# A change to a kernel

A Trainium2 kernel in raw Bass. Each change is traced through the code before it is run; then its result is given, and at the end why.

## The inputs

From the reference program:

~~~python
kernel_name = 'mk_seq_preln_d1_jaxref_r8_d9fec9'
~~~

The reference program's inputs, by name, type and shape:

~~~text
L0_attn_x: float32 [4, 1024, 128]
L0_attn_w_in: float32 [128, 128]
L0_attn_b_in: float32 [128]
L0_attn_conv_w: float32 [128, 128, 3]
L0_attn_conv_b: float32 [128]
L0_attn_A_log: float32 [128, 16]
L0_attn_D: float32 [128]
L0_attn_w_B: float32 [16, 128]
L0_attn_b_B: float32 [16]
L0_attn_w_C: float32 [16, 128]
L0_attn_b_C: float32 [16]
L0_attn_w_d1: float32 [8, 128]
L0_attn_b_d1: float32 [8]
L0_attn_w_d2: float32 [128, 8]
L0_attn_b_d2: float32 [128]
L0_attn_w_out: float32 [128, 128]
L0_attn_b_out: float32 [128]
L0_ffn_positions: int32 [128]
L0_ffn_theta: float32 [32]
L0_ffn_gamma1: float32 [128]
L0_ffn_gamma2: float32 [128]
L0_ffn_q_w: float32 [128, 1024]
L0_ffn_q_b: float32 [1024]
L0_ffn_k_w: float32 [128, 1024]
L0_ffn_k_b: float32 [1024]
L0_ffn_v_w: float32 [128, 1024]
L0_ffn_v_b: float32 [1024]
L0_ffn_o_w: float32 [1024, 128]
L0_ffn_o_b: float32 [128]
L0_ffn_router_w: float32 [128, 31]
L0_ffn_router_b: float32 [31]
L0_ffn_sh_w1: float32 [128, 128]
L0_ffn_sh_b1: float32 [128]
L0_ffn_sh_w2: float32 [128, 128]
L0_ffn_sh_b2: float32 [128]
L0_ffn_re_w1: float32 [31, 128, 128]
L0_ffn_re_b1: float32 [31, 128]
L0_ffn_re_w2: float32 [31, 128, 128]
L0_ffn_re_b2: float32 [31, 128]
~~~

## The kernel

This version passes the check below. Parts that the changes do not touch are left out, as marked.

~~~python
from contextlib import ExitStack
import numpy as np
import concourse.bass as bass
from concourse import mybir
ALU = mybir.AluOpType
ACT = mybir.ActivationFunctionType
AX_X = mybir.AxisListType.X
F32 = mybir.dt.float32
F32R = mybir.dt.float32r
BF16 = mybir.dt.bfloat16
P = 128
BATCH, SEQ, DM = 4, 1024, 128
TILES = SEQ // P
HALF = 512
HALVES = SEQ // HALF
TPH = HALF // P
STATES = 16
DT_RANK = 8
HEADS, HD = 16, 64
PAIRS = HEADS // 2
EXPERTS = 32
ROUTED = 31
TOP = 3
SLOTS = 4
SPLITS = PAIRS + 1
UNITS = EXPERTS * HALVES
HG_BUFS = 4
DOWN_LAG = 3
EPS = 1e-5
SCALE = HD ** -0.5
MASKED = -1e30
HIGHEST = 3e38
ENGINES = 5
C_B_IN, C_CONV_B, C_B_D1, C_B_D2, C_D, C_THETA, C_SIGN = range(7)
C_ALOG = 7
C_B1 = C_ALOG + STATES
C_QK = C_B1 + EXPERTS
NCOLS = C_QK + 4 * PAIRS
TWO_PI_A = 6.28125
TWO_PI_B = float(np.float32(np.round((2 * np.pi - TWO_PI_A) * 2.0 ** 17) / 2.0 ** 17))
TWO_PI_C = float(np.float32(2 * np.pi - TWO_PI_A - TWO_PI_B))
ROUNDER = float(1.5 * 2 ** 23)
PI_BELOW = 3.1415925
QUARTER = P // 4
UNITS_A = 2 * TILES
GROUPS = 2 * TILES + TILES
def unit(t):
    return t // 2, t % 2
def width(t):
    return P * (t // 2 + 1)
def cuts(t):
    w = width(t)
    return [(k, min(k + HALF, w)) for k in range(0, w, HALF)]
def group_at(t):
    return t if t < TILES else TILES + 2 * (t - TILES)
PT_STEP = (TPH - 1, TILES - 1)
PT_BLOCKS = tuple(PT_STEP[c] * (TPH - 1) + TPH * (c + 1) for c in range(HALVES))
PV_ALL = TPH + TILES
PV_FIRST = (0, TPH)
def pv_place(c, j):
    first = max(j - TPH * c, 0)
    at = PT_STEP[c] * first + j
    return slice(at, PT_STEP[c] * (TPH - 1) + j + 1, PT_STEP[c]), P * first
X_ALL = 14 * PAIRS
X_PAIR = 14
PROLOGUE_BANK = (7, 4, 5, 6)
V_AT = (9, 11)
SPREAD_AT, OUTPUT_AT = (12, 8), (14, 10)
NORM_AT = (0, 1, 2, 4, 6)
SUM_SLOT = 3
HIGH_AT = {5: (0, 0), 6: (0, 1), 9: (1, 0), 10: (1, 1)}
LOW_AT = {7: 0, 8: 1}
def x_at(p, kind, k, first, last):
    base = X_PAIR * p + 8
    if kind == "proj":
        return base + k + (2 if first else 0)
    if kind == "old":
        return base + (k if last else (8, 10)[k])
    if kind == "vals":
        return base + (11 if k else 10 if first else 9)
    return base + k + (2 if last else 12)
def program(nc, ins, out):
    with ExitStack() as ctx:
        def sb(name, shape, dt=F32, where=None):
            return (where or ctx).enter_context(nc.sbuf_tensor(name, shape, dt))
        def sem(name):
            return ctx.enter_context(nc.semaphore(name))
        ident = sb("ident", [P, P])
        row_masks = sb("row_masks", [P, HALF], BF16)
        fold32 = sb("fold32", [96, 32])
        fold = sb("fold", [96, 32], BF16)
        mean_of = sb("mean_of", [P, P])
# ... lines 93 to 170 left out
        row_sums = sb("row_sums", [P, UNITS_A], F32, a_ctx)
        inverse = sb("inverse", [P, UNITS_A], F32, a_ctx)
        inverse_wide = sb("inverse_wide", [P, HALF], F32, a_ctx)
# ... lines 174 to 211 left out
        ps = ctx.enter_context(nc.psum_tensor("ps", [P, 8, HALF], F32))
        def banks(a, n=2):
            return ps[:, a:a + n, :].rearrange("p a n -> p (a n)")
        T_BANK = 4
        CTX_BANK, X_BANK = 6, 7
        passed, part_done, weights_in = sem("passed"), sem("part_done"), sem("weights_in")
# ... lines 218 to 234 left out
        w_pair_high_ready, w_pair_split = sem("w_pair_high_ready"), sem("w_pair_split")
        x_out, x_taken = sem("x_out"), sem("x_taken")
        roped_ready, high_a, high_p = sem("roped_ready"), sem("high_a"), sem("high_p")
        low_p, low_d = sem("low_p"), sem("low_d")
        s_out, s_masked, least_ready, e_done = sem("s_out"), sem("s_masked"), sem("least_ready"), sem("e_done")
        t_out, t_taken = sem("t_out"), sem("t_taken")
        pv_out, inverted, inv_ready, ctx_ready = sem("pv_out"), sem("inverted"), sem("inv_ready"), sem("ctx_ready")
        acc_ready, resid_ready = sem("acc_ready"), sem("resid_ready")
        w12_in = [sem(f"w12_in{i}") for i in range(SLOTS)]
        router_out, aff_asked, aff_ready = sem("router_out"), sem("aff_asked"), sem("aff_ready")
        hid_out, hid_ready, gate_out, hg_ready, down_done = (
            sem("hid_out"), sem("hid_ready"), sem("gate_out"), sem("hg_ready"), sem("down_done"))
        an_split, hg_high_ready, hg_low_ready = sem("an_split"), sem("hg_high_ready"), sem("hg_low_ready")
        w12_high_ready, w12_split = sem("w12_high_ready"), sem("w12_split")
        gates_ready, g3_ready = sem("gates_ready"), sem("g3_ready")
        moe_taken, y_stored = sem("moe_taken"), sem("y_stored")
        DOWN_FREE = HALVES * SLOTS
        CREDITS = [(y_stored, 16), (a_taken, 2), (v_taken, 2), (scanned, 2), (bx_ready, 1),
                   (cs_used, 2), (c_taken, 1), (cs_ready, 2),
                   (e_done, 2), (t_taken, 2), (pv_out, PV_ALL), (inv_ready, 2), (ctx_ready, 1),
                   (high_a, 4), (high_p, 2), (low_p, 2), (low_d, 2), (roped_ready, 2),
                   (hid_ready, 2), (hg_ready, 2), (hg_low_ready, HG_BUFS), (down_done, DOWN_FREE)]
        block = ctx.enter_context(nc.Block())
        class Steps:
            def __init__(self, eng, s, base=0):
                self.eng, self.s, self.base, self.n = eng, s, base, 0
            def did(self, made):
                made.then_inc(self.s, 1)
                self.n += 1
            def wait(self):
                self.eng.wait_ge(self.s, self.base + self.n)
            def link(self, made):
                self.did(made)
                self.wait()
        PARTS, V_ANGLES, V_FIRST, V_STEPS, V_OUTS, A_OUTS, A_STEPS = 3, 14, 23, 118, 6, 20, 7
        GATE_BANK = 6
        def part_end(eng, k):
            eng.sem_inc(passed, 1)
            eng.drain().then_inc(part_done, 1)
            eng.wait_ge(part_done, ENGINES * k)
            eng.sem_inc(passed, 1)
        R_CONV, R_GATED, R_BOTH, R_NEXT, R_NEXT_ALL, R_OUT = range(6)
        RSTDS = 6
        def root_at(b, k):
            return 2 + b * RSTDS + k + 1
        def both(t):
            return t.rearrange("p i d -> p (i d)")
# ... lines 282 to 290 left out
        ALL_IN = 16 * len(loads)
        first_loads = [(cols[:, :], ins["cols"]), (pos[:, :], ins["c_pos"].broadcast_to((P, SEQ)))]
        @block.sync
        def _(sp):
            def load_x(i):
                sp.dma_start(xin[:, :, :], ins["x"][bass.ds(i, 1), :, :].rearrange("o (i p) d -> p (o i) d", p=P)
                             ).then_inc(x_in, 16)
# ... lines 298 to 306 left out
                def load_pair(pair, buf):
                    sp.dma_start(w_pair[buf][:, :, :], ins["w_pairs"][bass.ds(pair, 1), :, :, :].rearrange(
                        "o p s n -> p (o s) n")).then_inc(w_pair_in[buf], 16)
# ... lines 310 to 333 left out
            sp.wait_ge(y_stored, 16 * (BATCH + 1))
        def pool_copy(pool, dst, src):
            return pool.tensor_scalar(dst, src, 1.0, 0.0, ALU.mult, ALU.add)
        P_STEPS = 3
        @block.gpsimd
        def _(pool):
# ... lines 340 to 347 left out
            for i in range(2):
                pool.memset(k_low[i][0][HD:P, :].bitcast(F32), 0.0).then_inc(p_setup, 1)
            pool.wait_ge(p_setup, 3)
            for i in range(2):
                pool.memset(k_low[i][1][0:HD, :].bitcast(F32), 0.0).then_inc(p_setup, 1)
            pool.wait_ge(p_setup, 5)
            part_end(pool, 1)
            def inverse_root(at, n, eps=EPS):
                pool.wait_ge(ms_ready, at)
                pool.sem_inc(passed, 1)
                pool.tensor_scalar(ms[:, 0:n], ms[:, 0:n], eps, None, ALU.add).then_inc(ms_plus, 1)
                pool.wait_ge(ms_plus, at)
                pool.tensor_tensor(rstd[:, 0:n], ms[:, 0:n], neg_half[:, 0:n], ALU.pow).then_inc(rstd_ready, 1)
            inverse_root(1, TILES)
            inverse_root(2, 1)
            with pool.Fori(0, BATCH) as b:
# ... lines 364 to 381 left out
                pool.wait_ge(tok_ready, 3 * b + 2)
                pool.tensor_tensor(acc[:, :, :], xa[:, :, :], o_b_r.unsqueeze(1).broadcast_to((P, TILES, P)),
                                   ALU.add).then_inc(acc_ready, 1)
                def split_pair(s, turn_of, par, used):
                    pool.wait_ge(w_pair_in[par], 16 * (b * (SPLITS // 2 + (1 - par)) + turn_of + 1))
                    if used is not None:
                        pool.wait_ge(x_out, X_ALL * b + used)
                    pool.sem_inc(passed, 1)
                    pool_copy(pool, w_pair_high[par][:, :, :], w_pair[par][:, :, :]).then_inc(w_pair_high_ready, 1)
                    pool.wait_ge(w_pair_high_ready, SPLITS * b + s + 1)
                    pool.tensor_tensor(w_pair_low[par][:, :, :], w_pair[par][:, :, :],
                                       w_pair_high[par][:, :, :].bitcast(F32), ALU.subtract).then_inc(w_pair_split, 1)
                    pool.wait_ge(w_pair_split, SPLITS * b + s + 1)
                def prepare(p, par, x_of):
                    n = b * PAIRS + p
                    for g in range(4):
                        k, c = divmod(g, 2)
                        pool.wait_ge(x_taken, X_ALL * b + x_of(2 * g + 1) + 1)
                        pool.wait_ge(high_a, 4 * n + 2 + 2 * k)
                        pool.wait_ge((low_d, low_p)[k], 2 * n + 2)
                        pool.wait_ge(high_p, 2 * n + 2)
                        pool.tensor_tensor(roped[:, k, c * HALF:(c + 1) * HALF], turned[:, 0, g % 2, :],
                                           turned[:, 1, g % 2, :], ALU.add).then_inc(roped_ready, 1)
                    pool.wait_ge(roped_ready, 4 * n + 4 + 2)
                    for h in range(2):
                        own, other = slice(HD * h, HD * h + HD), slice(HD - HD * h, P - HD * h)
                        pool.sem_inc(passed, 1)
                        pool_copy(pool, k_high[par][h][other, :], roped[own, 1, :]).then_inc(high_p, 1)
                        pool.wait_ge(high_p, 2 * n + h + 1 + 2)
                    for h in range(2):
                        own = slice(HD * h, HD * h + HD)
                        pool.wait_ge(high_a, 4 * n + 2 + h + 1 + 4)
                        pool.tensor_tensor(k_low[par][h][own, :], roped[own, 1, :], k_high[par][h][own, :].bitcast(F32),
                                           ALU.subtract).then_inc(low_p, 1)
                        pool.wait_ge(low_p, 2 * n + h + 1 + 2)
                def input_roots():
                    inverse_root(root_at(b, R_NEXT), TILES)
                    pool.wait_ge(rstd_ready, root_at(b, R_NEXT))
                    inverse_root(root_at(b, R_NEXT_ALL), 1)
                    pool.wait_ge(rstd_ready, root_at(b, R_NEXT_ALL))
                def step(p, par, first):
                    prepare(p + 1, 1 - par, lambda k: x_at(p, "proj", k, first, False))
                split_pair(0, 0, 0, None)
                split_pair(1, 0, 1, None)
                prepare(0, 0, lambda k: k)
                step(0, 0, True)
                split_pair(2, 1, 0, 8)
                pool.sem_inc(passed, 1)
                with pool.Fori(0, PAIRS // 2 - 1) as r:
                    for k in range(2):
                        p = 2 * r + 1 + k
                        step(p, 1 - k, False)
                        split_pair(p + 2, r + 1 + k, 1 - k, x_at(p, "proj", 0, False, False))
                input_roots()
                part_end(pool, PARTS * b + 3)
                inverse_root(root_at(b, R_OUT), TILES)
                pool.wait_ge(ms_ready, root_at(b, R_OUT))
                steps.link(pool.tensor_tensor(both(resid[:, :, :]), both(resid[:, :, :]), both(acc[:, :, :]), ALU.add))
                pool.wait_ge(tok_ready, 3 * b + 4)
                pool.tensor_tensor(both(resid[:, :, :]), both(resid[:, :, :]), both(an[:, :, :]), ALU.add
                                   ).then_inc(resid_ready, 1)
                pool.wait_ge(resid_ready, b + 1)
                pool.sem_inc(passed, 1)
                with pool.Fori(0, EXPERTS // SLOTS) as r:
                    for k in range(SLOTS):
                        e = b * EXPERTS + r * SLOTS + k
                        pool.wait_ge(w12_in[k], 16 * (b * (EXPERTS // SLOTS) + r + 1))
                        pool.wait_ge(down_done, HALVES * (e + 1))
                        pool.sem_inc(passed, 1)
                        pool_copy(pool, w12_high[k][:, :, :], w12[k][:, :, :]).then_inc(w12_high_ready, 1)
                        pool.wait_ge(w12_high_ready, e + 1)
                        pool.tensor_tensor(w12_low[k][:, :, :], w12[k][:, :, :], w12_high[k][:, :, :].bitcast(F32),
# ... lines 454 to 456 left out
        def _(act):
            act.wait_ge(first_in, 16 * len(first_loads))
            act.activation(exp_a[:, :], cols[:, C_ALOG:C_ALOG + STATES], ACT.Exp).then_inc(a_setup, 1)
            act.wait_ge(v_setup, V_ANGLES)
# ... lines 461 to 463 left out
            def input_projection(at, normed):
                act.wait_ge(v_norm, normed)
                for c in range(2):
                    act.wait_ge(a_out, at + c + 1)
                    act.activation(xnT_m[:, c * HALF:(c + 1) * HALF], ps[:, c, :], ACT.Identity, bias=x_shift[:, :],
                                   scale=x_scale[:, :]).then_inc(a_taken, 1)
                for c in range(2):
                    act.wait_ge(a_out, at + 2 + c + 1)
                    act.activation(hpad[:, 1 + c * HALF:1 + (c + 1) * HALF], ps[:, c, :], ACT.Identity,
                                   bias=cols[:, C_B_IN:C_B_IN + 1]).then_inc(a_taken, 1)
            input_projection(0, 1)
            with act.Fori(0, BATCH) as b:
                def take(k, n, dst, func, bias=0.0, scale=1.0):
                    act.wait_ge(a_out, b * A_OUTS + k + 1)
                    act.activation(dst, ps[0:n, k % 2, :], func, bias=bias, scale=scale).then_inc(a_taken, 1)
                def col(c, n=P):
                    return cols[0:n, c:c + 1]
# ... lines 481 to 518 left out
                for c in range(2):
                    take(14 + c, P, xnT[:, c * HALF:(c + 1) * HALF], ACT.Identity)
                act.wait_ge(a_taken, b * A_OUTS + 16 + 2)
                act.activation(xn_high[:, :], xnT[:, :], ACT.Copy).then_inc(xn_high_ready, 1)
                def high(n, par, k, h):
                    own = slice(HD * h, HD * h + HD)
                    act.wait_ge(roped_ready, 4 * n + 2 * k + 2 + 2)
                    act.activation((q_split, k_high)[k][par][h][own, :], roped[own, k, :], ACT.Copy,
                                   scale=(-SCALE, 1.0)[k]).then_inc(high_a, 1)
                def exponentials(n, t):
                    act.wait_ge(least_ready, UNITS_A * n + t + 1)
                    if t in (0, TILES):
                        act.wait_ge(inv_ready, 2 * n + t // TILES + 1)
                    act.activation(probs[:, t % 2, 0:width(t)], banks(2 * (t % 2))[:, 0:width(t)], ACT.Exp,
                                   bias=least[:, t:t + 1], scale=-1.0, accum_out=row_sums[:, t:t + 1]).then_inc(e_done, 1)
                def keep_turned(n, t):
                    i, h = unit(t)
                    c, first = divmod(i, TPH)
                    for k, (k0, k1) in enumerate(cuts(t)):
                        g = group_at(t) + k
                        act.wait_ge(t_out, GROUPS * n + g + 1)
                        act.wait_ge(pv_out, PV_ALL * n + (TPH, PV_ALL)[c])
                        at = PT_STEP[c] * first
                        dst = probsT[c][:, h, at + k0 // P:at + k1 // P, :].rearrange("p j q -> p (j q)")
                        act.activation(dst, ps[:, T_BANK + g % 2, 0:k1 - k0], ACT.Copy).then_inc(t_taken, 1)
                def keep_factors(n, c, x):
                    act.wait_ge(x_out, X_ALL * b + x + 1)
                    act.wait_ge(ctx_ready, 2 * n + c + 1)
                    act.activation(factors[:, :], ps[:, X_BANK, :], ACT.Copy).then_inc(x_taken, 1)
                def step(p, par, first, last):
                    n = b * PAIRS + p
                    for t in range(UNITS_A):
                        exponentials(n, t)
                        if t == SPREAD_AT[1] and not first:
                            keep_factors(n - 1, 1, x_at(p, "old", 0, first, last))
                        if t == SPREAD_AT[0]:
                            keep_factors(n, 0, x_at(p, "own", 0, first, last))
                        if t in HIGH_AT and not last:
                            high(n + 1, 1 - par, *HIGH_AT[t])
                        if t > 0:
                            keep_turned(n, t - 1)
                        elif not first:
                            keep_turned(n - 1, UNITS_A - 1)
# ... lines 562 to 579 left out
                def gelu(e, c):
                    k = HALVES * (b * EXPERTS + e) + c
                    act.wait_ge(hid_out, k + 1)
                    act.wait_ge(hg_ready, k + 1)
                    act.sem_inc(passed, 1)
                    act.activation(hid[:, c, :], ps[:, c, :], ACT.Gelu,
                                   bias=cols[:, bass.ds(C_B1 + e, 1)]).then_inc(hid_ready, 1)
                def high_of_hg(e, buf, c):
                    k = HALVES * (b * EXPERTS + e) + c
                    act.wait_ge(hg_ready, k + 1 + 2)
                    act.wait_ge(down_done, k + 1 + DOWN_FREE - HG_BUFS)
                    act.activation(hg_high[:, buf, :], hg[:, buf, :], ACT.Copy).then_inc(hg_high_ready, 1)
# ... lines 592 to 614 left out
        def _(dve):
            dve.wait_ge(first_in, 16 * len(first_loads))
            su = Steps(dve, v_setup)
            def slink(made):
                su.did(made)
                dve.wait_ge(v_setup, su.n)
# ... lines 621 to 641 left out
            def root(at, made):
                made.then_inc(ms_ready, 1)
                dve.wait_ge(rstd_ready, at)
            def moments(src, n):
                for i in range(n):
                    st.did(dve.bn_stats(stats[:, i, :], src(i)))
                st.wait()
                dve.sem_inc(passed, 1)
                for i in range(n):
                    st.did(dve.bn_aggr(mv[:, i, :], stats[:, i, :]))
                st.wait()
            def mean_squares(at):
                st.link(dve.tensor_tensor(ms[:, :], mv[:, :, 0], mv[:, :, 0], ALU.mult))
                root(at, dve.tensor_tensor(ms[:, :], ms[:, :], mv[:, :, 1], ALU.add))
            def normed(dst, src, last):
                for i in range(TILES):
                    made = dve.tensor_scalar(dst[:, i, :], src(i), mv[:, i, 0:1], rstd[:, i:i + 1],
                                             ALU.subtract, ALU.mult)
                    last(i, made)
            def signal_last(s):
                return lambda i, made: made.then_inc(s, 1) if i == TILES - 1 else None
            def input_norm(phase, i, at, made_before, bank):
                if phase == 0:
# ... lines 665 to 694 left out
            with dve.Fori(0, BATCH) as b:
# ... lines 696 to 703 left out
                dve.tensor_scalar(nmb[:, 0:1], mv[:, 0, 0:1], rstd[:, 0:1], -1.0, ALU.mult, ALU.mult).then_inc(v_norm, 1)
                def three_parts(dst, src, high, rest, mid, last):
                    st.link(dve.tensor_copy(high, src))
                    st.did(dve.tensor_copy(dst[:, :, 0, :], high))
                    st.link(dve.tensor_tensor(rest, src, high, ALU.subtract))
                    st.link(dve.tensor_copy(mid, rest))
                    st.did(dve.tensor_copy(dst[:, :, 1, :], mid))
                    last(dve.tensor_tensor(dst[:, :, 2, :], rest, mid, ALU.subtract))
# ... lines 712 to 714 left out
                three_parts(bc_parts, bc_tok[:, :, :], bc_high[:, :, :], bc_rest[:, :, :], bc_mid[:, :, :],
                            lambda made: made.then_inc(bc_ready, 1))
                dve.wait_ge(a_step, A_STEPS * b + 6)
                st.link(dve.scalar_tensor_tensor(delta[:, :], z[:, :], 0.0, sp_log[:, :], ALU.max, ALU.add))
                dve.tensor_tensor(du[:, :], delta[:, :], h_act[:, :], ALU.mult).then_inc(delta_ready, 1)
                dve.wait_ge(delta_ready, b + 1)
                def drive(n, k):
                    dve.wait_ge(b_bcast, n + 1)
                    dve.wait_ge(scanned, n + 1)
                    dve.tensor_tensor(bx[:, k, :], du[:, :], banks(2), ALU.mult).then_inc(bx_ready, 1)
                def scan(n, k):
                    dve.wait_ge(bx_ready, n + 2)
                    dve.wait_ge(decay_ready, n + 1)
                    dve.wait_ge(cs_ready, n + 1)
                    dve.tensor_tensor_scan(state[:, k, :], banks(0), bx[:, k, :], 0.0, ALU.mult, ALU.add
                                           ).then_inc(scanned, 1)
# ... lines 731 to 744 left out
                root(root_at(b, R_GATED), dve.tensor_copy(ms[:, :], mv[:, :, 1]))
                normed(g_tok, g_ps, lambda i, made: made.then_inc(v_taken, 1) if i % TPH == TPH - 1 else None)
                for c in range(2):
                    dve.wait_ge(v_out, V_OUTS * b + 3 + c)
# ... lines 749 to 762 left out
                dve.tensor_tensor(xn_low[:, :], xnT[:, :], xn_high[:, :].bitcast(F32), ALU.subtract).then_inc(xn_split, 1)
                def turned_of(n, s, x, k, bank):
                    j, c = 2 * (k // 4) + k % 2, k // 2 % 2
                    sl = slice(c * HALF, (c + 1) * HALF)
                    dve.wait_ge(x_out, X_ALL * b + x + 1)
                    dve.wait_ge(roped_ready, 4 * n + k // 2 + 1)
                    dve.scalar_tensor_tensor(turned[:, k % 2, k // 2 % 2, :], ps[:, bank, :],
                                             cols[:, bass.ds(C_QK + 4 * s + j, 1)], (cos_t, sin_t)[k % 2][:, sl],
                                             ALU.add, ALU.mult).then_inc(x_taken, 1)
                def values(s, par, x, c, bank):
                    dve.wait_ge(x_out, X_ALL * b + x + 1)
                    dve.tensor_tensor(
                        vals[par][:, TPH * c:TPH * (c + 1), :, :].rearrange("p i h d -> p i (h d)"),
                        ps[:, bank, :].rearrange("p (i n) -> p i n", i=TPH),
                        v_b[:, bass.ds(P * s, P)].unsqueeze(1).broadcast_to((P, TPH, P)), ALU.add
                        ).then_inc(x_taken, 1)
                def low(n, par, h):
                    own, other = slice(HD * h, HD * h + HD), slice(HD - HD * h, P - HD * h)
                    dve.wait_ge(high_a, 4 * n + h + 1 + 4)
                    dve.scalar_tensor_tensor(q_split[par][h][other, :], roped[own, 0, :], -SCALE,
                                             q_split[par][h][own, :].bitcast(F32), ALU.mult, ALU.subtract
                                             ).then_inc(low_d, 1)
                def smallest(n, t):
                    bank = 2 * (t % 2)
                    dve.wait_ge(s_out, UNITS_A * n + t + 1)
                    if t < TILES:
                        scores = ps[:, bank, 0:width(t)]
                        dve.sem_inc(passed, 1)
                        dve.tensor_tensor_reduce(scores, scores, row_masks[:, HALF - width(t):HALF], 1.0, HIGHEST,
                                                 ALU.add, ALU.min, least[:, t:t + 1]).then_inc(least_ready, 1)
                    else:
                        scores = banks(bank)[:, 0:width(t)]
                        own = scores[:, width(t) - P:width(t)]
                        dve.tensor_tensor(own, own, row_masks[:, HALF - P:HALF], ALU.add).then_inc(s_masked, 1)
                        dve.wait_ge(s_masked, TILES * n + t - TILES + 1)
                        dve.tensor_reduce(least[:, t:t + 1], scores, AX_X, ALU.min).then_inc(least_ready, 1)
                def invert(n, c):
                    dve.wait_ge(e_done, UNITS_A * n + TILES * (c + 1) + 2)
                    own = inverse[:, TILES * c:TILES * (c + 1)]
                    dve.reciprocal(own, row_sums[:, TILES * c:TILES * (c + 1)]).then_inc(inverted, 1)
                    dve.wait_ge(inverted, 2 * n + c + 1)
                    dve.tensor_copy(inverse_wide[:, :].rearrange("p (t d) -> p t d", d=HD),
                                    own.unsqueeze(2).broadcast_to((P, TILES, HD))).then_inc(inv_ready, 1)
                def scale(n, c, x):
                    dve.wait_ge(x_taken, X_ALL * b + x + 1)
                    dve.wait_ge(pv_out, PV_ALL * n + (TPH, PV_ALL)[c] + PV_ALL)
                    dve.tensor_tensor(ctxT[:, :], ps[:, CTX_BANK, :], factors[:, :], ALU.mult).then_inc(ctx_ready, 1)
                def add_output(c, x):
                    dve.wait_ge(x_out, X_ALL * b + x + 1)
                    dve.wait_ge(x_taken, X_ALL * b + x)
                    dve.wait_ge(acc_ready, b + 1)
                    part = both(acc[:, TPH * c:TPH * (c + 1), :])
                    dve.tensor_tensor(part, part, ps[:, X_BANK, :], ALU.add).then_inc(x_taken, 1)
                def step(p, par, first, last):
                    n = b * PAIRS + p
                    def at(kind, k):
                        return x_at(p, kind, k, first, last)
                    for t in range(UNITS_A):
                        if t < 8 and not last:
                            turned_of(n + 1, p + 1, at("proj", t), t, X_BANK)
                        if t == SPREAD_AT[1] + 1 and not first:
                            scale(n - 1, 1, at("old", 0))
                        if t == OUTPUT_AT[1] and not first:
                            add_output(1, at("old", 1))
                        if t in V_AT and not last:
                            values(p + 1, 1 - par, at("vals", V_AT.index(t)), V_AT.index(t), X_BANK)
                        if t == SPREAD_AT[0] + 1:
                            scale(n, 0, at("own", 0))
                        if t == OUTPUT_AT[0]:
                            add_output(0, at("own", 1))
                        if t in LOW_AT and not last:
                            low(n + 1, 1 - par, LOW_AT[t])
                        if t == 1 and not first:
                            invert(n - 1, 1)
                        if t == TILES + 1:
                            invert(n, 0)
                        if last and t in NORM_AT:
                            input_norm(NORM_AT.index(t), b + 1, root_at(b, R_NEXT), 3 * b + 2, 1)
                        if t + 2 < UNITS_A:
                            smallest(n, t + 2)
                        elif not last:
                            smallest(n + 1, t + 2 - UNITS_A)
                for k in range(8):
# ... lines 846 to 859 left out
                add_output(1, X_ALL - 1)
                dve.wait_ge(x_taken, X_ALL * (b + 1))
                part_end(dve, PARTS * b + 3)
                moments(lambda i: acc[:, i, :], TILES)
# ... lines 864 to 875 left out
                dve.tensor_tensor(logits[:, :, 0:ROUTED], logits[:, :, 0:ROUTED],
                                  red[:, 0, :].unsqueeze(2).broadcast_to(wide), ALU.subtract).then_inc(aff_asked, 1)
                dve.wait_ge(aff_ready, b + 1)
                st.link(dve.tensor_reduce(red[:, 1, :], aff[:, :, 0:ROUTED], AX_X, ALU.add))
# ... lines 880 to 900 left out
                three_parts(gates, struck[:, :, :], g_high[:, :, :], g_rest[:, :, :], g_mid[:, :, :],
                            lambda made: made.then_inc(gates_ready, 1))
                assert st.n == V_STEPS, st.n
                def gated(e, buf, c):
                    k = HALVES * (b * EXPERTS + e) + c
                    dve.wait_ge(hid_ready, k + 3)
                    dve.wait_ge(gate_out, k + 1)
                    dve.wait_ge(hg_low_ready, k + 1)
                    dve.tensor_tensor(hg[:, buf, :], hid[:, c, :], ps[:, 2 + c, :], ALU.mult).then_inc(hg_ready, 1)
                def low_of_hg(e, buf, c):
                    k = HALVES * (b * EXPERTS + e) + c
                    dve.wait_ge(hg_high_ready, k + 1)
                    dve.tensor_tensor(hg_low[:, buf, :], hg[:, buf, :], hg_high[:, buf, :].bitcast(F32), ALU.subtract
                                      ).then_inc(hg_low_ready, 1)
# ... lines 915 to 931 left out
        def _(pe):
            part_end(pe, 1)
            def global_sums(i, bank):
                pe.wait_ge(partial_ready, i + 1)
                pe.matmul(ps[:, bank, 0:2], mean_of[:, :], partial[:, :], start=True, stop=True).then_inc(global_sum, 1)
            def turn(src, bank, n=P):
                for i in range(TPH):
                    made = pe.transpose(ps[0:n, bank, i * P:(i + 1) * P], src(i), ident[:, :])
                return made
            def cut(t, c, shift=0):
                return t[:, c * HALF + shift:(c + 1) * HALF + shift]
            def parts_product(o, w_high, w_low, x_high, x_low, first, last):
                pe.matmul(o, w_high, x_high, start=first, stop=False, skip_group_check=True)
                pe.matmul(o, w_high, x_low, start=False, stop=False, skip_group_check=True)
                return pe.matmul(o, w_low, x_high, start=False, stop=last, skip_group_check=True)
            def input_projection(at, made):
                pe.wait_ge(tok_ready, made)
                for c in range(2):
                    pe.wait_ge(a_taken, at + c + 1)
                    turn(lambda i: x0[:, TPH * c + i, :], c).then_inc(a_out, 1)
                pe.wait_ge(a_taken, at + 2 + 2)
                for c in range(2):
                    pe.matmul(ps[:, c, :], w_in[:, :], cut(xnT_m, c), start=True, stop=True).then_inc(a_out, 1)
            global_sums(0, 2)
            input_projection(0, 1)
            with pe.Fori(0, BATCH) as b:
                def a_bank(k):
                    pe.wait_ge(a_taken, b * A_OUTS + k + 1)
                def v_bank(k):
                    pe.wait_ge(v_taken, b * V_OUTS + k + 1)
                def halves(k, n, lhs, rhs, taps=1):
                    for c in range(2):
                        a_bank(k + c)
                        for t in range(taps):
                            made = pe.matmul(ps[0:n, c, :], lhs(t), rhs(c, t), start=(t == 0), stop=(t == taps - 1))
                        made.then_inc(a_out, 1)
# ... lines 968 to 980 left out
                for c in range(2):
                    a_bank(10 + c)
                    turn(lambda i: bc_parts[:, TPH * c + i, :, :].rearrange("p a n -> p (a n)"), c, 96).then_inc(a_out, 1)
                pe.wait_ge(a_taken, b * A_OUTS + 12 + 2)
                pe.sem_inc(passed, 1)
                def broadcast_b(i):
                    pe.wait_ge(bx_ready, b * STATES + i + 1)
                    for c in range(2):
                        made = pe.matmul(ps[:, 2 + c, :], fold[:, bass.ds(i, 1)].broadcast_to((96, P)),
                                         cut(bc3, c), start=True, stop=True)
                    made.then_inc(b_bcast, 1)
                def broadcast_c(i):
                    pe.wait_ge(c_taken, b * STATES + i + 1)
                    for c in range(2):
                        made = pe.matmul(ps[:, 4 + c, :], fold[:, bass.ds(STATES + i, 1)].broadcast_to((96, P)),
                                         cut(bc3, c), start=True, stop=True)
                    made.then_inc(c_bcast, 1)
                def add_state(i, k):
                    pe.wait_ge(cs_ready, b * STATES + i + 3)
                    for c in range(2):
                        made = pe.matmul(ps[:, 6 + c, :], ident[:, :], cut(cs[:, k, :], c), start=False, stop=False,
                                         skip_group_check=True)
                    made.then_inc(cs_used, 1)
# ... lines 1004 to 1020 left out
                for c in range(2):
                    v_bank(c)
                    turn(lambda i: hc[:, (TPH * c + i) * P:(TPH * c + i + 1) * P], 2 + c).then_inc(v_out, 1)
                for c in range(2):
                    pe.wait_ge(v_taken, b * V_OUTS + c + 1 + 2)
                    a_bank(12 + c)
                    turn(lambda i: g_tok[:, TPH * c + i, :], c).then_inc(a_out, 1)
                for c in range(2):
                    pe.wait_ge(a_taken, b * A_OUTS + 12 + c + 1 + 2)
# ... lines 1030 to 1036 left out
                for c in range(2):
                    a_bank(14 + c)
                    turn(lambda i: xa[:, TPH * c + i, :], c).then_inc(a_out, 1)
                pe.wait_ge(xn_split, b + 1)
                def bank_free(x):
                    pe.wait_ge(x_taken, X_ALL * b + x)
                def project(k, par, bank):
                    j, c = 2 * (k // 4) + k % 2, k // 2 % 2
                    parts_product(ps[:, bank, :], w_pair_high[par][:, j, :], w_pair_low[par][:, j, :],
                                  cut(xn_high, c), cut(xn_low, c), True, True).then_inc(x_out, 1)
                def values(s, c, bank):
                    for i in range(TPH):
                        at = TPH * c + i
                        made = pe.matmul(ps[:, bank, i * P:(i + 1) * P], xnT[:, at * P:(at + 1) * P],
                                         v_w[:, bass.ds(P * s, P)], start=True, stop=True)
                    made.then_inc(x_out, 1)
                def scores(n, par, t):
                    i, h = unit(t)
                    if t == 0:
# ... lines 1056 to 1058 left out
                        pe.wait_ge(low_p, 2 * n + 2 + 2)
                    pe.wait_ge(e_done, UNITS_A * n + t + 1)
                    q = q_split[par][h][:, i * P:(i + 1) * P]
                    for k, (k0, k1) in enumerate(cuts(t)):
                        o = ps[:, 2 * (t % 2) + k, 0:k1 - k0]
                        pe.matmul(o, q, k_high[par][h][:, k0:k1], start=True, stop=False)
                        made = pe.matmul(o, q, k_low[par][h][:, k0:k1], start=False, stop=True)
                    made.then_inc(s_out, 1)
                def turn_probs(n, t):
                    pe.wait_ge(e_done, UNITS_A * n + t + 1 + 2)
                    for k, (k0, k1) in enumerate(cuts(t)):
                        g = group_at(t) + k
                        pe.wait_ge(t_taken, GROUPS * n + g + 1)
                        for at in range(k0, k1, P):
                            made = pe.transpose(ps[:, T_BANK + g % 2, at - k0:at - k0 + P], probs[:, t % 2, at:at + P],
                                                ident[:, :])
                        made.then_inc(t_out, 1)
                def weigh_values(n, par, c, js):
                    if 0 in js:
                        pe.wait_ge(t_taken, GROUPS * n + (TILES, GROUPS)[c] + 2)
                        pe.wait_ge(ctx_ready, 2 * n + c + 1)
                    for j in js:
                        place, at = pv_place(c, j)
                        for g in range(2):
                            made = pe.matmul(ps[HD * g:HD * (g + 1), CTX_BANK, at:HALF].rearrange("p (i q) -> p i q", q=P),
                                             vals[par][:, j, g, :], probsT[c][:, g, place, :], start=(j == 0),
                                             stop=(j == TPH * (c + 1) - 1), skip_group_check=True)
                        made.then_inc(pv_out, 1)
                def spread_inverses(n, c):
                    pe.wait_ge(inv_ready, 2 * n + c + 1 + 2)
                    for i in range(TPH):
                        made = pe.transpose(ps[:, X_BANK, i * P:(i + 1) * P], inverse_wide[:, i * P:(i + 1) * P],
                                            ident[:, :])
                    made.then_inc(x_out, 1)
                def output(n, p, c):
                    pe.wait_ge(ctx_ready, 2 * n + c + 1 + 1)
                    for i in range(TPH):
                        made = pe.matmul(ps[:, X_BANK, i * P:(i + 1) * P], ctxT[:, i * P:(i + 1) * P],
                                         o_w[:, bass.ds(p, 1), :].rearrange("p o n -> p (o n)"), start=True, stop=True)
                    made.then_inc(x_out, 1)
                def step(p, par, first, last):
                    n = b * PAIRS + p
                    def at(kind, k):
                        return x_at(p, kind, k, first, last)
                    for t in range(UNITS_A):
                        if t < 8 and not last:
                            if t == 0:
                                pe.wait_ge(w_pair_split, SPLITS * b + p + 2)
                            bank_free(at("proj", t))
                            project(t, 1 - par, X_BANK)
                        if t == SPREAD_AT[1] and not first:
                            bank_free(at("old", 0))
                            spread_inverses(n - 1, 1)
                        if t == OUTPUT_AT[1] and not first:
                            bank_free(at("old", 1))
                            output(n - 1, p - 1, 1)
                        if t in V_AT and not last:
                            bank_free(at("vals", V_AT.index(t)))
                            values(p + 1, V_AT.index(t), X_BANK)
                        if t == SPREAD_AT[0]:
                            bank_free(at("own", 0))
                            spread_inverses(n, 0)
                        if t == OUTPUT_AT[0]:
                            bank_free(at("own", 1))
                            output(n, p, 0)
                        if t in (1, 3, 5, 7) and not first:
                            weigh_values(n - 1, 1 - par, 1, (t - 1, t))
                        if t in (10, 11):
                            weigh_values(n, par, 0, (2 * t - 20, 2 * t - 19))
                        if t > 0:
                            turn_probs(n, t - 1)
                        elif not first:
                            turn_probs(n - 1, UNITS_A - 1)
                        if last and t == SUM_SLOT:
                            global_sums(b + 1, 1)
                        if t + 2 < UNITS_A:
                            scores(n, par, t + 2)
                        elif not last:
                            scores(n + 1, 1 - par, t + 2 - UNITS_A)
                pe.wait_ge(w_pair_split, SPLITS * b + 1)
                for x in range(10):
                    if x >= 4:
                        bank_free(x - 3)
                    if x < 8:
                        project(x, 0, PROLOGUE_BANK[x % 4])
                    else:
                        values(0, x - 8, PROLOGUE_BANK[x % 4])
                for t in range(2):
                    scores(b * PAIRS, 0, t)
                step(0, 0, True, False)
                with pe.Fori(0, PAIRS // 2 - 1) as r:
                    for k in range(2):
# ... lines 1151 to 1161 left out
                for c in range(2):
                    a_bank(16 + c)
                    turn(lambda i: an[:, TPH * c + i, :], c).then_inc(a_out, 1)
                pe.wait_ge(a_taken, b * A_OUTS + 18 + 2)
                for i in range(TILES):
# ... lines 1167 to 1170 left out
                def hidden(e, slot, c):
                    k = HALVES * (b * EXPERTS + e) + c
                    if c == 0:
                        pe.wait_ge(w12_split, b * EXPERTS + e + 1)
                    pe.wait_ge(hid_ready, k + 1)
                    parts_product(ps[:, c, :], w12_high[slot][:, 0, :], w12_low[slot][:, 0, :], cut(an_high, c),
                                  cut(an_low, c), True, True).then_inc(hid_out, 1)
                def gate_row(e, c):
                    k = HALVES * (b * EXPERTS + e) + c
                    pe.wait_ge(hg_ready, k + 1)
                    pe.matmul(ps[:, 2 + c, :], fold[:, bass.ds(e, 1)].broadcast_to((96, P)), cut(g3, c), start=True,
                              stop=True).then_inc(gate_out, 1)
                def up(e, slot, c):
                    hidden(e, slot, c)
                    gate_row(e, c)
                def down(e, slot, c):
                    k = HALVES * (b * EXPERTS + e) + c
                    buf = (HALVES * slot + c) % HG_BUFS
                    pe.wait_ge(hg_low_ready, k + 1 + HG_BUFS)
                    parts_product(ps[:, 4 + c, :], w12_high[slot][:, 1, :], w12_low[slot][:, 1, :], hg_high[:, buf, :],
                                  hg_low[:, buf, :], False, False).then_inc(down_done, 1)
                pe.wait_ge(an_split, b + 1)
                pe.wait_ge(a_taken, b * A_OUTS + 22 + 2)
# ... lines 1194 to 1219 left out
                for c in range(2):
                    pe.wait_ge(moe_taken, 2 * b + c + 1)
                    v_bank(4 + c)
                    turn(lambda i: moeT[:, (TPH * c + i) * P:(TPH * c + i + 1) * P], 2 + c).then_inc(v_out, 1)
                part_end(pe, PARTS * b + 4)
def constants():
    eye = np.eye(P, dtype=np.float32)
    q, k = np.arange(P)[:, None], np.arange(P)[None, :]
    masks = np.stack([np.where(k > q, MASKED, 0.0), np.where(k < q, MASKED, 0.0)], 1).astype(np.float32)
    fold = (np.arange(96)[:, None] % 32 == np.arange(32)[None, :]).astype(np.float32)
    quarters = np.zeros((P, 4, HD), np.float32)
    for g in range(4):
        quarters[QUARTER * g, g, :] = 1.0
    resets = (np.arange(TILES * EXPERTS) % EXPERTS != 0).astype(np.float32)[None]
    return dict(c_ident=eye, c_quarters=quarters, c_masks=masks, c_fold=fold,
                c_pos=np.arange(SEQ, dtype=np.float32)[None], c_resets=resets)
def kernel(**inputs):
# ... lines 1237 to 1245 left out
    cols[:, C_THETA] = np.tile(f["theta"], P // f["theta"].shape[0])
# ... lines 1247 to 1275 left out
    ins = {k[3:]: nc.dram_tensor(k, v.shape, mybir.dt.from_np(v.dtype), kind="ExternalInput").ap()
           for k, v in arrays.items()}
    out = nc.dram_tensor("out_0", (BATCH, SEQ, DM), F32, kind="ExternalOutput").ap()
# ... lines 1279 to 1282 left out
~~~

## The check

Each version is built for the chip and then run in the instruction-level simulator with its race detector on. The run must end, and the outputs must be finite and agree with the reference within bounds. A version can fail by a data race, a semaphore race, a deadlock, NaN or inf, wrong values, a read of memory that it has not written, or a refusal by the build. The simulator fills memory that was never written with NaN and refuses most reads of bytes that still belong to an earlier tile. The race detector takes semaphore waits and drains, with what follows from them, as order. Queue order serves between TensorE's matmuls and transposes, except in the row-tile case below; on another engine it does not order a compute instruction's write after an earlier compute instruction's read, whatever the distance. It also counts as data races, when nothing orders them, two engines on one PSUM bank and 32-partition quadrant, reads included; two matmuls from different row tiles of one tiling mode into one bank and quadrant; and two Pool instructions in which different Q7 cores both read or both write the same 16 partitions, the cores being counted from each operand's start partition. A wait on an engine's compute instruction covers its earlier compute instructions. Most reads of SBUF or PSUM bytes last written under another tensor's name are refused, padding included.

## Change 1, to the kernel above

~~~diff
--- before.py
+++ after.py
@@ -64,20 +64,26 @@
 X_ALL = 14 * PAIRS
 X_PAIR = 14
 PROLOGUE_BANK = (7, 4, 5, 6)
-V_AT = (9, 11)
-SPREAD_AT, OUTPUT_AT = (12, 8), (14, 10)
+V_AT = (9, 10)
+SPREAD_AT, OUTPUT_AT = (12, 8), (14, 11)
+PV_NEW_AT, PV_OLD_AT = (11, 12), (1, 3, 5, 7)
 NORM_AT = (0, 1, 2, 4, 6)
 SUM_SLOT = 3
 HIGH_AT = {5: (0, 0), 6: (0, 1), 9: (1, 0), 10: (1, 1)}
 LOW_AT = {7: 0, 8: 1}
+def parts(n, slots, t):
+    each = n // len(slots)
+    return tuple(range(each * slots.index(t), each * (slots.index(t) + 1)))
+def proj_bank(k):
+    return 3 if k in (1, 3, 5) else 7
 def x_at(p, kind, k, first, last):
     base = X_PAIR * p + 8
     if kind == "proj":
         return base + k + (2 if first else 0)
     if kind == "old":
-        return base + (k if last else (8, 10)[k])
+        return base + (k if last else (8, 11)[k])
     if kind == "vals":
-        return base + (11 if k else 10 if first else 9)
+        return base + k + (10 if first else 9)
     return base + k + (2 if last else 12)
 def program(nc, ins, out):
     with ExitStack() as ctx:
@@ -251,7 +257,7 @@
         DOWN_FREE = HALVES * SLOTS
         CREDITS = [(y_stored, 16), (a_taken, 2), (v_taken, 2), (scanned, 2), (bx_ready, 1),
                    (cs_used, 2), (c_taken, 1), (cs_ready, 2),
-                   (e_done, 2), (t_taken, 2), (pv_out, PV_ALL), (inv_ready, 2), (ctx_ready, 1),
+                   (e_done, 2), (t_taken, 2), (pv_out, PV_ALL), (inverted, 2), (ctx_ready, 1),
                    (high_a, 4), (high_p, 2), (low_p, 2), (low_d, 2), (roped_ready, 2),
                    (hid_ready, 2), (hg_ready, 2), (hg_low_ready, HG_BUFS), (down_done, DOWN_FREE)]
         block = ctx.enter_context(nc.Block())
@@ -392,7 +398,15 @@
                     pool.tensor_tensor(w_pair_low[par][:, :, :], w_pair[par][:, :, :],
                                        w_pair_high[par][:, :, :].bitcast(F32), ALU.subtract).then_inc(w_pair_split, 1)
                     pool.wait_ge(w_pair_split, SPLITS * b + s + 1)
-                def prepare(p, par, x_of):
+                def widen(n, c, read):
+                    pool.wait_ge(inverted, 2 * n + c + 1 + 2)
+                    if read is not None:
+                        pool.wait_ge(x_out, X_ALL * b + read + 1)
+                    pool.sem_inc(passed, 1)
+                    pool_copy(pool, inverse_wide[:, :].rearrange("p (t d) -> p t d", d=HD),
+                              inverse[:, TILES * c:TILES * (c + 1)].unsqueeze(2).broadcast_to((P, TILES, HD))
+                              ).then_inc(inv_ready, 1)
+                def prepare(p, par, x_of, between):
                     n = b * PAIRS + p
                     for g in range(4):
                         k, c = divmod(g, 2)
@@ -402,6 +416,7 @@
                         pool.wait_ge(high_p, 2 * n + 2)
                         pool.tensor_tensor(roped[:, k, c * HALF:(c + 1) * HALF], turned[:, 0, g % 2, :],
                                            turned[:, 1, g % 2, :], ALU.add).then_inc(roped_ready, 1)
+                    between()
                     pool.wait_ge(roped_ready, 4 * n + 4 + 2)
                     for h in range(2):
                         own, other = slice(HD * h, HD * h + HD), slice(HD - HD * h, P - HD * h)
@@ -420,10 +435,14 @@
                     inverse_root(root_at(b, R_NEXT_ALL), 1)
                     pool.wait_ge(rstd_ready, root_at(b, R_NEXT_ALL))
                 def step(p, par, first):
-                    prepare(p + 1, 1 - par, lambda k: x_at(p, "proj", k, first, False))
+                    n = b * PAIRS + p
+                    if not first:
+                        widen(n - 1, 1, x_at(p, "proj", 0, False, False) - 2)
+                    prepare(p + 1, 1 - par, lambda k: x_at(p, "proj", k, first, False),
+                            lambda: widen(n, 0, None if first else x_at(p, "old", 0, False, False)))
                 split_pair(0, 0, 0, None)
                 split_pair(1, 0, 1, None)
-                prepare(0, 0, lambda k: k)
+                prepare(0, 0, lambda k: k, lambda: None)
                 step(0, 0, True)
                 split_pair(2, 1, 0, 8)
                 pool.sem_inc(passed, 1)
@@ -432,7 +451,11 @@
                         p = 2 * r + 1 + k
                         step(p, 1 - k, False)
                         split_pair(p + 2, r + 1 + k, 1 - k, x_at(p, "proj", 0, False, False))
+                n = b * PAIRS + PAIRS - 1
+                widen(n - 1, 1, x_at(PAIRS - 1, "old", 0, False, True) - 2)
                 input_roots()
+                widen(n, 0, x_at(PAIRS - 1, "old", 0, False, True))
+                widen(n, 1, x_at(PAIRS - 1, "own", 0, False, True))
                 part_end(pool, PARTS * b + 3)
                 inverse_root(root_at(b, R_OUT), TILES)
                 pool.wait_ge(ms_ready, root_at(b, R_OUT))
@@ -528,7 +551,7 @@
                 def exponentials(n, t):
                     act.wait_ge(least_ready, UNITS_A * n + t + 1)
                     if t in (0, TILES):
-                        act.wait_ge(inv_ready, 2 * n + t // TILES + 1)
+                        act.wait_ge(inverted, 2 * n + t // TILES + 1)
                     act.activation(probs[:, t % 2, 0:width(t)], banks(2 * (t % 2))[:, 0:width(t)], ACT.Exp,
                                    bias=least[:, t:t + 1], scale=-1.0, accum_out=row_sums[:, t:t + 1]).then_inc(e_done, 1)
                 def keep_turned(n, t):
@@ -798,11 +821,8 @@
                         dve.tensor_reduce(least[:, t:t + 1], scores, AX_X, ALU.min).then_inc(least_ready, 1)
                 def invert(n, c):
                     dve.wait_ge(e_done, UNITS_A * n + TILES * (c + 1) + 2)
-                    own = inverse[:, TILES * c:TILES * (c + 1)]
-                    dve.reciprocal(own, row_sums[:, TILES * c:TILES * (c + 1)]).then_inc(inverted, 1)
-                    dve.wait_ge(inverted, 2 * n + c + 1)
-                    dve.tensor_copy(inverse_wide[:, :].rearrange("p (t d) -> p t d", d=HD),
-                                    own.unsqueeze(2).broadcast_to((P, TILES, HD))).then_inc(inv_ready, 1)
+                    dve.reciprocal(inverse[:, TILES * c:TILES * (c + 1)], row_sums[:, TILES * c:TILES * (c + 1)]
+                                   ).then_inc(inverted, 1)
                 def scale(n, c, x):
                     dve.wait_ge(x_taken, X_ALL * b + x + 1)
                     dve.wait_ge(pv_out, PV_ALL * n + (TPH, PV_ALL)[c] + PV_ALL)
@@ -819,7 +839,7 @@
                         return x_at(p, kind, k, first, last)
                     for t in range(UNITS_A):
                         if t < 8 and not last:
-                            turned_of(n + 1, p + 1, at("proj", t), t, X_BANK)
+                            turned_of(n + 1, p + 1, at("proj", t), t, proj_bank(t))
                         if t == SPREAD_AT[1] + 1 and not first:
                             scale(n - 1, 1, at("old", 0))
                         if t == OUTPUT_AT[1] and not first:
@@ -1085,7 +1105,7 @@
                                              stop=(j == TPH * (c + 1) - 1), skip_group_check=True)
                         made.then_inc(pv_out, 1)
                 def spread_inverses(n, c):
-                    pe.wait_ge(inv_ready, 2 * n + c + 1 + 2)
+                    pe.wait_ge(inv_ready, 2 * n + c + 1)
                     for i in range(TPH):
                         made = pe.transpose(ps[:, X_BANK, i * P:(i + 1) * P], inverse_wide[:, i * P:(i + 1) * P],
                                             ident[:, :])
@@ -1104,8 +1124,8 @@
                         if t < 8 and not last:
                             if t == 0:
                                 pe.wait_ge(w_pair_split, SPLITS * b + p + 2)
-                            bank_free(at("proj", t))
-                            project(t, 1 - par, X_BANK)
+                            bank_free(at("proj", t) - (1 if 0 < t < 7 else 0))
+                            project(t, 1 - par, proj_bank(t))
                         if t == SPREAD_AT[1] and not first:
                             bank_free(at("old", 0))
                             spread_inverses(n - 1, 1)
@@ -1121,10 +1141,10 @@
                         if t == OUTPUT_AT[0]:
                             bank_free(at("own", 1))
                             output(n, p, 0)
-                        if t in (1, 3, 5, 7) and not first:
-                            weigh_values(n - 1, 1 - par, 1, (t - 1, t))
-                        if t in (10, 11):
-                            weigh_values(n, par, 0, (2 * t - 20, 2 * t - 19))
+                        if t in PV_OLD_AT and not first:
+                            weigh_values(n - 1, 1 - par, 1, parts(TILES, PV_OLD_AT, t))
+                        if t in PV_NEW_AT:
+                            weigh_values(n, par, 0, parts(TPH, PV_NEW_AT, t))
                         if t > 0:
                             turn_probs(n, t - 1)
                         elif not first:
~~~

### Trace

1. Hunks in order.
- Constants: `V_AT` (9, 10), `OUTPUT_AT` (14, 11), `PV_NEW_AT` (11, 12); new `parts` and `proj_bank` (bank 3 for k = 1, 3, 5); `x_at` renumbers "old" and "vals".
- `CREDITS`: the credit of 2 moves from `inv_ready` to `inverted`.
- Pool: new `widen` reads `inverse`, writes `inverse_wide`, waits on `inverted` and `x_out`, raises `inv_ready`; `prepare` gains `between`; calls are added in `step` and around `input_roots`.
- ACT: `exponentials` waits on `inverted`.
- DVE: `invert` loses its own wait and the copy; `turned_of` reads `proj_bank(t)`.
- PE: `spread_inverses` waits without `+ 2`; `project` writes `proj_bank(t)` behind a shorter `bank_free`; `weigh_values` moves.

2. Does `x_at` match PE's order? Middle step p = 1, base 22: projections 22..29, t = 8 old0 = 30, t = 9 and 10 vals = 31 and 32, t = 11 old1 = 33, t = 12 own0 = 34, t = 14 own1 = 35; the next base is 36. First step, base 8: prologue 0..9, projections 10..17, vals 18 and 19, own 20 and 21. Last step, base 106: old 106 and 107, own 108 and 109, tail up to 111 = `X_ALL - 1`. All three agree with the formulas. `parts` gives (0,1), (2,3), (4,5), (6,7) and (0,1), (2,3), the old index sets.

3. Does the shorter `bank_free` guard each bank? For p = 1:
- t = 0 (bank 7) waits `x_taken` ≥ 22, so own1 = 21 is taken.
- t = 2 (bank 7) waits 23: item 22 taken. t = 3 (bank 3) waits 24: item 23 taken.
- t = 6 (bank 7) waits 27: item 26 (k = 4) taken.
- t = 7 (bank 7) waits the full 29: k = 6 taken.
Items 22..29 are all taken by DVE's `turned_of`. ACT's increment for item 30 needs `bank_free(30)` first, so no ACT increment can fill any of these counts.

4. Bank 3 against the scores. The Trainium skill, in "PSUM — Partial Sum Buffer", says two engines on one bank and quadrant collide even at different addresses. `scores` writes bank `2 * (t % 2) + k`; bank 3 needs odd t and `width(t)` > 512, so units 9, 11, 13, 15. Units 1..7 have widths 128..512, and `exponentials` and `smallest` then stay inside bank 2.
- Projection k = 1 after unit 15 of the previous pair: at t = 0 `turn_probs(n - 1, 15)` waits `e_done` ≥ 16(n−1) + 18, which with credit 2 is that exponential; it in turn waited on `least_ready`.
- `scores(n, 9)`, issued at t = 7, follows `bank_free(at("proj", 7))`, which covers the read of k = 5.
- First step: PE waits `xn_split`, raised by DVE after `normed(g_tok, g_ps, ...)`.
Each group opens with `start=True`, so stale written-bits do not count. Bank 3 is ordered at both ends.

5. Counts. After `invert(n, c)`, `inverted` = 2n + c + 3, the value `widen` waits for. ACT's 2n + c + 1 means `invert(n - 1, c)` has read `row_sums` before `accum_out` overwrites it; for n = 0 the credit supplies 1 and 2. Pool's calls per batch run (0,0), (0,1), (1,0), ..., (6,0), (6,1), (7,0), (7,1): 16 increments, so `inv_ready` = 2n + c + 1 after `widen(n, c)`, matching PE.

6. `inverse_wide` overwritten while PE transposes it? `widen(n - 1, 1)` at p = 1 has read = 22 − 2 = 20, own0 of step 0, the previous spread. `widen(n, 0)` waits for old0 = 30. The last three wait for 104 (own0 of p = 6, 92 + 12), 106 and 108. The `None` case follows the drain in `part_end(pool, PARTS * b + 3)` and PE's part end. The first reader follows the first `widen`, which fills all 512 columns.

7. New hazard: DVE's `reciprocal` overwriting `inverse` that Pool reads. `widen(n - 1, 0)` → `inv_ready` → spread → `x_out` → ACT `keep_factors` at t = 12 of step n − 1; `invert(n, 0)` waits for exponential (n, 7), issued after that ACT wait. For c = 1, `keep_factors(n - 1, 1)` sits at t = 8 of step n and `invert(n, 1)` waits for exponential (n, 15). The chain holds in both halves.

8. The removed `dve.wait_ge(inverted, ...)` also ordered DVE against itself. The later DVE writes have their own waits: `turned` by `roped_ready`, `least` and the masked scores by `s_out`, `vals` by `x_out`, `q_split` by `high_a`, `inverse` by `e_done`, `acc` by `x_taken` ≥ x, `ctxT` by `x_taken` and `pv_out`. The body of `input_norm` is left out.

9. Legality. `inverse` and `inverse_wide` are float32 SBUF tensors, so Pool touches no PSUM. Both operands span 128 partitions from 0, so each Q7 core keeps its own 16, and the shapes are both (128, 8, 64). The neighbours use `turned`, `roped`, `w_pair_low` and `rstd`, not these bytes. No space is added.

10. Deadlock, middle step. Pool first waits for `invert(n - 1, 1)` at DVE's t = 1. `turned_of` for k = 0, 1 waits `roped_ready` ≥ 4(n+1) + 1, two fewer after the credit, which the previous `prepare` met. `w_pair_split` for PE's t = 0 was raised before `step`.
`between` holds `k_high` and `k_low` until `invert(n, 0)` at DVE's t = 9. DVE's way there needs:
- `low`, hence ACT's `high` at t = 5, 6, hence `roped` groups 0 and 1;
- `scale(n - 1, 1)`, hence spread old0, hence `widen(n - 1, 1)`;
- `values`, from PE's t = 9.
None waits on this step's `high_p` or `low_p`; `scores(n + 1, 0)` needs `low_p` only at t = 14. No cycle forms.

11. Moved work. `output(n - 1, p - 1, 1)` at t = 11 waits `ctx_ready` ≥ 2n + 1, the scale of t = 9, and `weigh_values(n, par, 0, (0, 1))` waits the same count before reopening `CTX_BANK`. `scale(n, 0)` at t = 13 waits `pv_out` ≥ 12n + 16, completed by PE at t = 12, and follows `add_output(1)`, whose `x_out` wait covers the read of `ctxT`. `vals[1 - par]` is written at t = 9, 10 behind `x_out` from matmuls issued after the `weigh_values` of t = 1..7; the Trainium skill, in "TensorE: Matmul & The Clock Gate", states that matmuls end in program order.

12. Last step. Pool runs `widen(n - 1, 1)` before `input_roots`; `invert(n - 1, 1)` precedes phase 1 of `input_norm` at t = 1. `widen(n, 0)` follows the roots, whose phases end at t = 6, before PE needs it at t = 12. Phase 0 and the tail calls of `invert` and `spread_inverses` are left out.

13. Weighing. No printed line gives a miscount, an unordered access or a cycle. The riskiest new access is the projection into bank 3, closed by `pe.wait_ge(e_done, UNITS_A * n + t + 1 + 2)` in `turn_probs` and by the full `bank_free` at t = 7. The remaining doubt lies in the unprinted phase 0 and tail. The version is expected to pass.

Verdict before the run: it passes the check (chance of passing: 85 in 100).

### Result

The version failed with a data race.

~~~text
RaceCondition: Serialization hazard (Pool instruction with Q7 core 4 writing SBUF partitions 64-79 then Pool instruction with Q7 core 0 writing SBUF partitions 64-79): the earlier instruction is Pool instruction #60 and engine Pool is only synchronized with Pool instructions through #59 when the current instruction issues; two Q7 cores both reading, or both writing, the same 16 SBUF partitions at the same time can corrupt data and hang the Pool engine (seen on trn2 hardware). Make the Pool engine wait for the earlier instruction's completion before it issues the current one.
Earlier instruction:
I-508 :  PL TensorScalarPtr out=[dt.float32@inverse_wide_set:[[512, 128], [1, 512]]] in=[dt.float32@inverse_set:[[16, 128], [1, 8], [0, 64]], 1, 0] op0=AluOpType.mult reverse0=False op1=AluOpType.add reverse1=False apply_transpose=False is_tensor_scalar_addr=False is_scalar_tensor_tensor=False is_tensor_tensor_scan=False negate_second_output=False  update:S[inv_ready]++1
Current instruction:
I-513 :  PL TensorScalarPtr out=[dt.float32r@k_high10_set+65536:[[1024, 64], [1, 1024]]] in=[dt.float32@roped_set+1024:[[2048, 64], [1, 1024]], 1, 0] op0=AluOpType.mult reverse0=False op1=AluOpType.add reverse1=False apply_transpose=False is_tensor_scalar_addr=False is_scalar_tensor_tensor=False is_tensor_tensor_scan=False negate_second_output=False  update:S[high_p]++1
~~~

## Trying a fix

The message pairs two Pool copies. Pool #60 (I-508), the earlier one, is `widen` writing `inverse_wide` over 128 partitions, so Q7 core 4 writes 64-79. I-513 is the `k_high` copy with h = 0: `other` starts at partition 64, so core 0 writes 64-79. The Pool engine is synchronized only through #59, the last `roped` add, because `pool.wait_ge(roped_ready, 4 * n + 4 + 2)` counts nothing later. The line `between()` set it off by putting `widen` between that add and the copies. Step 9 checked `widen` alone, not its successor. One repair is to make Pool wait for `widen` to complete: `inv_ready` then stands at 2n + c + 1. Waiting inside `widen` covers every call; moving `between()` ahead of the adds would change the waiting order of step 10.

~~~diff
--- before.py
+++ after.py
@@ -407,4 +407,5 @@
                               inverse[:, TILES * c:TILES * (c + 1)].unsqueeze(2).broadcast_to((P, TILES, HD))
                               ).then_inc(inv_ready, 1)
+                    pool.wait_ge(inv_ready, 2 * n + c + 1)
                 def prepare(p, par, x_of, between):
                     n = b * PAIRS + p
~~~

Pool now sees #60 complete before I-513 issues, for both halves h. The count is exact, since `inv_ready` has no credit and only `widen` raises it, in the order (n, 0), (n, 1). Pool waits on its own issued instruction, so no cycle is added, and the next increment follows the wait. The remaining risk is a fault that the first message hid, most likely in the unprinted tail or phase 0 of `input_norm`, where DVE lost its own wait. Chance of passing: 85 in 100.

The patched version passed the check.

The run confirms the cause; the patched version was not run on a chip. The patch cures the fault. At the `widen` calls outside `between()` it orders more than this hazard needs: the Pool instructions printed after them also start at partition 0, or come after the wait on `roped_ready` or a drain. No other printed place needs mending. The try says step 9 "checked `widen` alone"; it also compared the neighbours' bytes. The forecast's remaining risk rested on left-out lines.

## Why change 1 failed

The deciding rule comes from the check's description: Q7 cores count from each operand's start partition, and two Pool instructions in which different cores both read or both write the same 16 partitions need order, whatever the tensors.

In the passing kernel, `pool.wait_ge(roped_ready, 4 * n + 4 + 2)` covered the last Pool instruction before the copy. The Trainium skill, "GPSIMD Engine Reference", agrees that consecutive Pool instructions are no barrier between cores.

The trace in hindsight. Step 9 went wrong: "The neighbours use `turned`, `roped`, `w_pair_low` and `rstd`, not these bytes." It took shared bytes to be the condition for a Pool hazard, and it checked the core mapping only for the new copy's own operands. Its list omits the output of the next Pool instruction after `between()`, although step 10 noted that "`between` holds `k_high` and `k_low`".

The printed code showed it: the slice `other`, the semaphore named in the only wait on a Pool count between the two copies, and the Q7 rule in the check's description were all in view. Step 13's "No printed line gives a miscount, an unordered access or a cycle" was therefore false, and so was its placing of the remaining doubt in the unprinted phase 0 and tail. The count of `inv_ready` in step 5 holds, and the patched version's wait uses it.

To carry over. When a Pool instruction is inserted, compare the start partitions of its output with the outputs, and of its inputs with the inputs, of the Pool instructions before and after it, even on unrelated tensors. Where different Q7 cores would both write, or both read, the same 16 partitions, check that before the later instruction issues, Pool waits on the earlier one, on a Pool compute instruction after it, or on something that follows from such a wait, or drains.
